# A change to a kernel

A Trainium2 kernel in raw Bass. Each change is traced through the code before it is run; then its result is given, and at the end why.

## The inputs

From the reference program:

~~~python
kernel_name = 'mk_prb_d1_jaxref_r8_197b30'
_drawn_inputs = setup_inputs
def setup_inputs(seed: int=0):
    np.random.seed(seed)
    _w = jnp.asarray
    def _L0_attn_setup():
        import jax, jax.numpy as jnp
        import numpy as np
        import math
        HIDDEN = 128
        HEADS = 16
        HEAD_DIM = HIDDEN // HEADS
        key = jax.random.key(seed)
        ks = jax.random.split(key, 7)
        B, S = (2, 256)
        scale = 1.0 / math.sqrt(HIDDEN)
        return {'x': jax.random.normal(ks[0], (B, S, HIDDEN), dtype=jnp.float32), 'Wq': jax.random.normal(ks[1], (HIDDEN, HIDDEN), dtype=jnp.float32) * scale, 'Wk': jax.random.normal(ks[2], (HIDDEN, HIDDEN), dtype=jnp.float32) * scale, 'Wv': jax.random.normal(ks[3], (HIDDEN, HIDDEN), dtype=jnp.float32) * scale, 'Wo': jax.random.normal(ks[4], (HIDDEN, HIDDEN), dtype=jnp.float32) * scale, 'quantum_phase': jax.random.normal(ks[5], (HEADS, HEAD_DIM), dtype=jnp.float32), 'quantum_amplitude': jnp.ones((HEADS, HEAD_DIM), dtype=jnp.float32)}
    _L0_attn_in = _L0_attn_setup()
    def _L0_ffn_setup():
        import jax, jax.numpy as jnp
        import numpy as np
        TOP_K = 2
        key = jax.random.key(seed)
        k1, k2, k3, k4 = jax.random.split(key, 4)
        B, S, H, F, E = (2, 256, 128, 352, 8)
        hidden_states = jax.random.normal(k1, (B, S, H), dtype=jnp.float32)
        wqkv = jax.random.normal(k2, (3 * E, H), dtype=jnp.float32) * 0.02
        w1 = jax.random.normal(k3, (E, 2 * F, H), dtype=jnp.float32) * 0.02
        w2 = jax.random.normal(k4, (E, H, F), dtype=jnp.float32) * 0.02
        return {'hidden_states': hidden_states, 'wqkv': wqkv, 'w1': w1, 'w2': w2}
    _L0_ffn_in = _L0_ffn_setup()
    _d = {'L0_attn_x': _L0_attn_in['x'], 'L0_attn_Wq': _L0_attn_in['Wq'], 'L0_attn_Wk': _L0_attn_in['Wk'], 'L0_attn_Wv': _L0_attn_in['Wv'], 'L0_attn_Wo': _L0_attn_in['Wo'], 'L0_attn_quantum_phase': _L0_attn_in['quantum_phase'], 'L0_attn_quantum_amplitude': _L0_attn_in['quantum_amplitude'], 'L0_ffn_wqkv': _L0_ffn_in['wqkv'], 'L0_ffn_w1': _L0_ffn_in['w1'], 'L0_ffn_w2': _L0_ffn_in['w2']}
    _x0 = _d['L0_attn_x']
    _d['L0_attn_x'] = jax.random.normal(jax.random.fold_in(jax.random.key(seed), 1), (1, 2048, 128), dtype=_x0.dtype)
    del _x0
    return _d
def setup_inputs(seed=0):
    import zlib
    import numpy as np
    out = dict(_drawn_inputs(seed))
    spreads = {'L0_attn_quantum_amplitude': (1.0, 0.6)}
    factors = {'L0_attn_Wq': 3.564,
     'L0_attn_Wk': 3.18,
     'L0_attn_quantum_phase': 3.175,
     'L0_ffn_wqkv': 8.0,
     'L0_ffn_w1': 8.0,
     'L0_ffn_w2': 8.0}
    for name, (base, spread) in spreads.items():
        noise = np.random.default_rng([zlib.crc32(name.encode()), seed]).standard_normal(out[name].shape)
        drawn = base * np.exp(spread * noise) if base else spread * noise
        out[name] = jnp.asarray(drawn.astype(out[name].dtype))
    for name, factor in factors.items():
        out[name] = (out[name] * factor).astype(out[name].dtype)
    return out
~~~

## The kernel

This version passes the check below. Parts that the changes do not touch are left out, as marked.

~~~python
from contextlib import ExitStack
import numpy as np
import concourse.bass as bass
from concourse import mybir
F32 = mybir.dt.float32
BF16 = mybir.dt.bfloat16
F16 = mybir.dt.float16
ALU = mybir.AluOpType
ACT = mybir.ActivationFunctionType
AX = mybir.AxisListType.X
P = 128
S = 2048
DM = 128
H = 16
D = 8
E = 8
F = 352
NT = S // P
CW = 512
NC = S // CW
FCH = [(0, 128), (128, 128), (256, 96)]
NF = len(FCH)
TILES = (2 * S + E * (P - 1)) // P
GROUP = 4
GROUPS = -(-TILES // GROUP)
ROW_PAIRS = -(-TILES // 2)
FP = NF * P
WITH_PLACE = DM + 4
# ... lines 29 to 35 stand in the diff
SCORE_TILES = H * PER_HEAD
QUADS = PER_HEAD // NC
HALVES = 2
# ... lines 39 to 67 stand in the diff
PI_A = 6.28125
PI_B = float(np.float32(2.0 ** -20 * np.floor((TWO_PI - PI_A) * 2.0 ** 20)))
PI_C = float(TWO_PI - PI_A - PI_B)
ROUND = 12582912.0
# ... lines 72 to 78 stand in the diff
MOST = 1e33
ONES = 3
STAGES = 4
OPERAND = 64.0
SHIFT_STEP = 2048.0
TO_SHIFT = OPERAND * OPERAND / SHIFT_STEP
ABOVE = 30.0 / ISQ8 * TO_SHIFT
def build(nc, x, Wq, Wk, Wv, Wo, phase, amp, wqkv, w1, w2, ident_in, desc_in, cs_in, sel_in, tri_in, below_in, count_in, heads_in, earlier_in, of_head_in, places_in, out):
# ... lines 87 to 96 left out
    with ExitStack() as ctx:
        def sb(name, shape, dt):
            return ctx.enter_context(nc.sbuf_tensor(name, shape, dt))
        def sem(name):
# ... lines 101 to 109 stand in the diff
        parts_f32 = store[:].bitcast(F32)
        gathered = parts_f32[:, 3 * S:5 * S].rearrange("p (t r d) -> p t r d", r=2, d=DM)
        total = gathered[:, :, 0, :]
        staged = parts_f32[:, 0:STAGES * (2 * F + FP)].rearrange("p (a n) -> p a n", a=STAGES)
# ... lines 114 to 121 left out
        ident = sb("ident", [P, P], F32)
# ... lines 123 to 126 left out
        ones = sb("ones", [P, P], F32)
# ... lines 128 to 132 left out
        earlier = sb("earlier_h", [1, H, H], F32)
# ... lines 134 to 146 left out
        wqkvT = sb("wqkvT", [P, 3 * E], F32)
# ... lines 148 to 154 left out
        mix = sb("mix", [P, NT, 3 * E], F32)
# ... lines 156 to 160 left out
        tokens = sb("tokens", [P, E], F32)
        slot_of = gate[:, 3, :, :]
        tri = sb("tri", [P, P], F32)
        below = sb("below", [P, E, E], F32)
        count = sb("count", [1, TILES, E], F32)
        tiles_of = sb("tiles_of", [P, 6, E], F32)
        before = sb("before", [P, E, E], F32)
# ... lines 168 to 184 left out
        vh = sb("vh", [P, 2, NT, 32], F32)
        qa = [sb(f"qa{i}", [P, S], F16) for i in range(2)]
        ka = sb("ka", [P, 2 + EXACT, HALF], F16)
        m4 = sb("m4", [P, EXACT * NT, 2], F32)
        mx = sb("mx", [P, EXACT * NT], F32)
        shift = sb("shift", [P, 2, P], F16)
        exact_shift = sb("exact_shift", [EXACT * NT, P], F16)
        osb = sb("osb", [P, CW], F32)
# ... lines 193 to 197 left out
        whole_mx = sb("whole_mx", [P, NT], F32)
        whole_shift = sb("whole_shift", [NT, P], F32)
# ... lines 200 to 206 stand in the diff
        route_ld, head_ld = sem("route_ld"), sem("head_ld")
        dve_step, var_ready, sd_ready, xn_ready = (sem(n) for n in ("dve_step", "var_ready", "sd_ready", "xn_ready"))
# ... lines 209 to 212 left out
        chosen_ready, rank_ps, slot_ready, owner_ready, zeros_ready, rows_ready, zeros_wr, scattered = (
            sem(n) for n in ("chosen_ready", "rank_ps", "slot_ready", "owner_ready", "zeros_ready", "rows_ready", "zeros_wr", "scattered"))
        norm_parts, kmean_ready = sem("norm_parts"), sem("kmean_ready")
        proj_ps, rot_ready, v_ps, v_ready, ones_ready = (sem(n) for n in ("proj_ps", "rot_ready", "v_ps", "v_ready", "ones_ready"))
        x_kept, paired_ready = sem("x_kept"), sem("paired_ready")
        hi_ready, parts_ready, scratch_wr = (sem(n) for n in ("hi_ready", "parts_ready", "scratch_wr"))
        square_ps, square_ready, other_ready, order_ready = (
            sem(n) for n in ("square_ps", "square_ready", "other_ready", "order_ready"))
        squared_ready, norms_ps, reach_ready, reach_ps, reach_row = (
            sem(n) for n in ("squared_ready", "norms_ps", "reach_ready", "reach_ps", "reach_row"))
        other_ps, shift_ready, shift_wr = (sem(n) for n in ("other_ps", "shift_ready", "shift_wr"))
# ... lines 224 to 235 left out
        m_ready, m_reduced, mx_ready, mxT_ready, exact_shift_ready = (
            sem(n) for n in ("m_ready", "m_reduced", "mx_ready", "mxT_ready", "exact_shift_ready"))
        o_copied, o_turned, rden_ready, attn_ready = (sem(n) for n in ("o_copied", "o_turned", "rden_ready", "attn_ready"))
# ... lines 239 to 245 left out
        block = ctx.enter_context(nc.Block())
        def after(eng, signal, value):
            if not (isinstance(value, int) and value <= 0):
                eng.wait_ge(signal, value)
# ... lines 250 to 261 left out
        def tiles_of_quad(q):
            return range(NC * q, NC * q + NC)
        def groups_for(n):
            whole, rest = divmod(n, RING)
# ... lines 266 to 303 stand in the diff
            return range(2 * r, min(2 * r + 2, SCORE_GROUPS))
        def load_operands(eng, h, q, k, half, loaded):
            def one(ap):
                return ap.rearrange("o a r n -> (o a r) n")
            at = 64 * half
            cols = slice(HALF * half, HALF * half + HALF)
            eng.dma_start(q[at + 1:at + 1 + ROWS, :], one(scratch[0, bass.ds(h, 1), 0:1, :, :])).then_inc(loaded, 16)
            eng.dma_start(q[at + 1 + ROWS:at + KQ, :], one(scratch[0, bass.ds(h, 1), :, :, :])).then_inc(loaded, 16)
            eng.dma_start(k[at + 1:at + 1 + 2 * ROWS, :], one(scratch[1, bass.ds(h, 1), :, :, cols])).then_inc(loaded, 16)
            eng.dma_start(k[at + 1 + 2 * ROWS:at + KQ, :], one(scratch[1, bass.ds(h, 1), 0:1, :, cols])).then_inc(loaded, 16)
# ... lines 314 to 317 left out
        def _(sp):
            for i in range(4):
                sp.dma_start(acc[:, 4 * i:4 * i + 4, :], x_v[:, 4 * i:4 * i + 4, :]).then_inc(x_in[i], 16)
            sp.dma_start(ident[:], ident_in).then_inc(ident_ld, 16)
# ... lines 322 to 395 left out
            sp.wait_ge(scratch_wr, 4 * 16)
            sp.wait_ge(rows_ready, 1)
# ... lines 398 to 405 left out
            sp.wait_ge(xt_ready, NC)
            sp.dma_start(kept_x, xnT[:, 0:S]).then_inc(x_kept, 16)
            for r, _, _ in rounds():
                m, step = expert_step(r)
# ... lines 410 to 412 left out
                        sp.wait_ge(score_ready, issued)
                        load_head(p)
# ... lines 415 to 421 stand in the diff
                    load_rows(1)
# ... lines 423 to 431 stand in the diff
                            load_operands(sp, h, qe[:, i, :], ka[:, 2 + i, :], half, exact_ld)
                if step == 1 and m + STAGES - 1 < TILES:
                    stage_weights(m + STAGES - 1)
                if step == 1 and m % 2 == 1 and m // 2 + 2 < ROW_PAIRS:
# ... lines 436 to 465 left out
        def _(pool):
            nc.gpsimd.memset(vh[:], 0.0).then_inc(zeros_ready, 1)
            nc.gpsimd.memset(vaug[:], 1.0).then_inc(ones_ready, 1)
            nc.gpsimd.memset(ka[:], SHIFT_STEP).then_inc(rows_ready, 1)
            nc.gpsimd.memset(before_t[:], 0.0).then_inc(ones_ready, 1)
            nc.gpsimd.memset(ones[:], 1.0).then_inc(ones_ready, 1)
            pool.wait_ge(wmat_ld, 4 * 16)
            nc.gpsimd.tensor_tensor(squared_w[:], wmat[:, 0:2, :], wmat[:, 0:2, :], ALU.mult).then_inc(squared_ready, 1)
            for c in range(NC):
# ... lines 475 to 478 left out
                nc.gpsimd.tensor_tensor(paired_x[:, CW * c:CW * c + CW], xnT[:, CW * c:CW * c + CW], xnT[:, CW * c + 1:CW * c + CW + 1],
                                        ALU.add).then_inc(paired_ready, 1)
            def head_values(p):
# ... lines 482 to 484 left out
                nc.gpsimd.tensor_copy(vh[:, p % 2, :, 0:D + 1], vaug[:, bass.ds(h, 1), :, :].rearrange("p o t d -> p (o t) d")).then_inc(vh_ready, 1)
            def scatter_result(m):
                if m == 0:
                    pool.wait_ge(rows_of_ready, 1)
# ... lines 489 to 494 stand in the diff
            pool.wait_ge(order_ready, 1)
            head_values(0)
            head_values(1)
            pool.wait_ge(xn_ready, NT)
            pool.wait_ge(slot_ready, 1)
            pool.wait_ge(placed, 4)
            def scatter_rows(j):
# ... lines 502 to 516 stand in the diff
                if w in result_at:
                    scatter_result(result_at[w])
        @block.scalar
        def _(act):
            for src, at in ((phase, 0), (amp, 1)):
                act.dma_start(ang[:, at, :], src).then_inc(phase_ld, 16)
# ... lines 523 to 525 left out
            nc.scalar.copy(wqkvT[:], ps[:, 2, 0:3 * E]).then_inc(wqkv_ready, 1)
            act.wait_ge(ang_ready, 1)
            nc.scalar.activation(ang[:, 5, :], ang[:, 4, :], ACT.Sin, scale=0.5).then_inc(sin_ready, 1)
            for c in range(NC):
                act.wait_ge(xt_ps, c + 1)
                nc.scalar.copy(xnT[:, CW * c:CW * c + CW], ps[:, c % 2, :]).then_inc(xt_ready, 1)
            act.wait_ge(xt_ready, 1)
            nc.scalar.copy(xnT[:, S:S + 1], xnT[:, 0:1]).then_inc(wrap_ready, 1)
            act.wait_ge(ident_ld, 16)
            nc.scalar.activation(warm[:], ident[:, 0:1], ACT.Sqrt)
# ... lines 536 to 542 stand in the diff
            def square(i):
                if i < 2:
# ... lines 545 to 549 left out
            def other_of(g):
                heads_of = slice(HALF_HEADS * g, HALF_HEADS * g + HALF_HEADS)
                act.wait_ge(square_ready, g + 1)
# ... lines 553 to 611 left out
        def _(dve):
            chain = [0]
            def then(ins):
                chain[0] += 1
                ins.then_inc(dve_step, 1)
                dve.wait_ge(dve_step, chain[0])
# ... lines 618 to 660 left out
            def key_weights(g):
                dve.wait_ge(const_ld, 3 * 16)
                dve.wait_ge(norm_parts, 2 * g + 2)
                nc.vector.tensor_scalar(sel16[:, g, :], sel[:], square_sum[:, 2 * g + 1:2 * g + 2], 1.0 / S,
                                        ALU.mult, ALU.mult).then_inc(kmean_ready, 1)
            def mean_squares(g):
                heads_of = slice(HALF_HEADS * g, HALF_HEADS * g + HALF_HEADS)
                dve.wait_ge(square_ps, g + 1)
                nc.vector.tensor_copy(mean_square[:, :, heads_of],
                                      ps[:, FIRST_BANKS[g], 0:NT * HALF_HEADS].rearrange("p (t h) -> p t h", t=NT)).then_inc(square_ready, 1)
            def shifts(g):
                dve.wait_ge(other_ps, g + 1)
                nc.vector.tensor_scalar(shift[:, g, :], ps[:, SIDE_BANK, P:2 * P], -TO_SHIFT, None, ALU.mult).then_inc(shift_ready, 1)
# ... lines 674 to 705 left out
            def order_rest():
                first_half = rank[:, 0, 0:HALF_HEADS]
                then(nc.vector.tensor_tensor(first_half, first_half, chosen[:, 1, :], ALU.mult))
                then(nc.vector.scalar_tensor_tensor(first_half, chosen[:, 0, :], -1.0, first_half, ALU.mult, ALU.add))
                place(H)
                order_heads(EARLY, H, H)
# ... lines 712 to 727 left out
            def over_j(ap):
                return ap.unsqueeze(3).to_broadcast([P, NT, E, E])
            def over_e(ap):
                return ap.unsqueeze(2).to_broadcast([P, NT, E, E])
            def by_token(ap):
# ... lines 733 to 739 stand in the diff
                dve.wait_ge(gexp_out, 1)
                then(nc.vector.tensor_reduce(gate[:, 1, :, :], pair[:], AX, ALU.add))
                then(nc.vector.tensor_tensor(pair[:], pair[:], over_e(mix[:, :, 2 * E:3 * E]), ALU.mult))
                then(nc.vector.tensor_reduce(gate[:, 2, :, :], pair[:], AX, ALU.add))
# ... lines 744 to 758 left out
                nc.vector.tensor_reduce(tokens[:], before_t[:, 0, 8:8 + NT, :].rearrange("p t e -> p e t"), AX, ALU.add).then_inc(chosen_ready, 1)
                for i in range(4):
                    then(nc.vector.tensor_tensor(before_t[:, (i + 1) % 2, 8:8 + NT, :], before_t[:, i % 2, 8:8 + NT, :],
                                                 before_t[:, i % 2, 8 - (1 << i):8 - (1 << i) + NT, :], ALU.add))
# ... lines 763 to 774 stand in the diff
                nc.vector.tensor_copy(slot[:], slot_f[:]).then_inc(slot_ready, 1)
                then(nc.vector.tensor_tensor(tiles_of[0:1, 5, :], tiles_of[0:1, 3, :], tiles_of[0:1, 2, :], ALU.add))
                then(nc.vector.tensor_tensor(ended[:], count[:], tiles_of[0:1, 5, :].unsqueeze(1).to_broadcast([1, TILES, E]), ALU.is_ge))
# ... lines 778 to 781 left out
            def rows_out(m):
                dve.wait_ge(xg_ld[m // 2 % 2], (m // 4 + 1) * 4 * 16)
                after(dve, g_ready, m - 1)
                nc.vector.transpose(xgT[:, m % 2, :], xg[:, m % 4, :]).then_inc(xgT_ready, 1)
            def take_a(m):
# ... lines 787 to 789 left out
                nc.vector.scalar_tensor_tensor(turned_gate[:, k, :], turned_gate[:, k, :], 1.0, ps[:, SIDE_BANK, 0:FP],
                                               ALU.add, ALU.mult).then_inc(a_taken, 1)
            def take_g(m):
                k = m % 2
                dve.wait_ge(g_ready, m + 1)
                dve.wait_ge(a_taken, m + 1)
                after(dve, y_ready, m - 1)
                nc.vector.scalar_tensor_tensor(hidT[:, k, :, :].rearrange("p f s -> p (f s)"), turned_gate[:, k, :], 0.5,
                                               ps[:, SIDE_BANK, 0:FP], ALU.mult, ALU.mult).then_inc(hidT_ready, 1)
            def result_out(m):
                dve.wait_ge(y_ready, m + 1)
                after(dve, y_wr[m % 4], m // 4 * 16)
                nc.vector.tensor_scalar(y[:, m % 4, :], ps[:, SIDE_BANK, FP:FP + DM], weight_of[:, m:m + 1], None,
                                        ALU.mult).then_inc(y_copied, 1)
# ... lines 804 to 826 left out
            def add_results():
                dve.wait_ge(results_ld, 4 * 16)
                for r in range(2):
                    for q in range(4):
                        if r == 1:
                            dve.wait_ge(y_added, q + 1)
                        here = acc[:, 4 * q:4 * q + 4, :]
                        nc.vector.tensor_tensor(here, here, gathered[:, 4 * q:4 * q + 4, r, :], ALU.add).then_inc(y_added, 1)
# ... lines 835 to 841 stand in the diff
                dve.wait_ge(o_copied, p + 1)
                after(dve, attn_ready, p)
                after(dve, sums_kept, p)
                nc.vector.transpose(osbT[:], osb[:]).then_inc(o_turned, 1)
                dve.wait_ge(o_turned, p + 1)
                nc.vector.tensor_copy(weight_sums[:, p, :], turned[:, :, D]).then_inc(sums_kept, 1)
# ... lines 848 to 894 stand in the diff
                    dve.wait_ge(rot_ready, 12 + r - LATE_AT)
                    rotate(12 + r - LATE_AT)
                if r in PARTS_AT:
                    dve.wait_ge(rot_ready, 16)
# ... lines 899 to 907 stand in the diff
            then(nc.vector.tensor_scalar(in_range[:, 0, :], all_sums, LEAST, None, ALU.is_ge))
            then(nc.vector.scalar_tensor_tensor(in_range[:, 1, :], all_sums, MOST, in_range[:, 0, :], ALU.is_le, ALU.mult))
            nc.vector.tensor_reduce(fine[:], in_range[:, 1, :], AX, ALU.add).then_inc(fine_ready, 1)
            def add_attention(r, q):
                dve.wait_ge(fin_ps, 4 * r + q + 1)
                nc.vector.tensor_tensor(total[:, 4 * q:4 * q + 4, :], acc[:, 4 * q:4 * q + 4, :],
                                        ps[:, SUM_BANKS[q], :].rearrange("p (t d) -> p t d", t=4), ALU.add).then_inc(fin_ready, 1)
# ... lines 915 to 952 left out
        def _(pe):
            pe.wait_ge(ident_ld, 16)
            pe.wait_ge(const_ld, 3 * 16)
            nc.tensor.transpose(ps[:, 2, 0:3 * E], wqkv_sb[:], ident[0:3 * E, 0:3 * E]).then_inc(wqkv_ps, 1)
            def turn_x(c):
                if c >= 2:
                    pe.wait_ge(xt_ready, c - 1)
                for k in range(4):
                    pe.wait_ge(xn_ready, 4 * c + k + 1)
                    ins = nc.tensor.transpose(ps[:, c % 2, P * k:P * k + P], xn[:, 4 * c + k, :], ident[:])
                ins.then_inc(xt_ps, 1)
            def rotate(n):
# ... lines 965 to 967 left out
                    pe.wait_ge(xt_ready, max(c + 1, n + 1))
# ... lines 969 to 975 stand in the diff
                                           xnT[:, CW * c:CW * c + CW], start=True, stop=True, tile_position=(0, 64 * half))
                ins.then_inc(proj_ps, 1)
            def values(t):
                if t % 4 == 0:
# ... lines 980 to 986 stand in the diff
            def square_sums(g):
                pe.wait_ge(norm_parts, 2 * g + 2)
                pe.wait_ge(kmean_ready, g + 1)
                for t in range(NT):
                    at = t * HALF_HEADS
                    ins = nc.tensor.matmul(ps[:, FIRST_BANKS[g], at:at + HALF_HEADS], squares[2 * g][:, P * t:P * t + P], sel16[:, g, :],
                                           start=True, stop=True)
                ins.then_inc(square_ps, 1)
            def turn_other(g):
                pe.wait_ge(other_ready, g + 1)
                nc.tensor.transpose(ps[:, SIDE_BANK, P:2 * P],
                                    other[:, HALF_HEADS * g:HALF_HEADS * g + HALF_HEADS, :].rearrange("p h t -> p (h t)"),
                                    ident[:]).then_inc(other_ps, 1)
            def column_norms():
                pe.wait_ge(squared_ready, 1)
                pe.wait_ge(ones_ready, ONES)
                for which in range(2):
                    ins = nc.tensor.matmul(ps[:, SIDE_BANK, which:which + 1], squared_w[:, which, :], ones[:, 0:1], start=True, stop=True)
                ins.then_inc(norms_ps, 1)
            def sum_by_head():
                pe.wait_ge(reach_ready, 1)
# ... lines 1008 to 1022 stand in the diff
            pe.wait_ge(wqkv_ready, 1)
# ... lines 1024 to 1045 left out
            pe.wait_ge(shift_ready, 1)
            for t in range(NT):
                mix_tokens(t)
            def widen(m, b, ready):
# ... lines 1050 to 1055 stand in the diff
                after(pe, y_copied, m)
                if b == 1:
                    pe.wait_ge(a_taken, m + 1)
                for f, (f0, n) in enumerate(FCH):
                    for c in range(0, n, 32):
                        ins = nc.tensor.matmul(ps[c:c + 32, SIDE_BANK, P * f:P * f + P],
                                               w1_of[m % STAGES][:, F * b + f0 + c:F * b + f0 + c + 32],
                                               xgT[:, m % 2, :], start=True, stop=True, tile_position=(0, c))
                ins.then_inc(ready, 1)
            def result(m):
                pe.wait_ge(hidT_ready, m + 1)
                after(pe, y_copied, m)
                for f, (f0, n) in enumerate(FCH):
                    for c in range(0, P, 32):
                        ins = nc.tensor.matmul(ps[c:c + 32, SIDE_BANK, FP:FP + DM], hidT[0:n, m % 2, f, c:c + 32],
                                               w2_of[m % STAGES][0:n, f, :], start=f == 0, stop=f == NF - 1, tile_position=(0, c))
                ins.then_inc(y_ready, 1)
            def expert_work(r):
                m, step = expert_step(r)
# ... lines 1075 to 1107 left out
            def scores(g):
                after(pe, exp_done, g - 1)
                for n in group_tiles(g):
                    p, o, c, b = tile_at(n)
                    if n % PER_HEAD == 0 and p < PLAIN:
                        pe.wait_ge(aug_ld[p % 2], (p // 2 + 1) * 10 * 16)
                    elif n % PER_HEAD == 0:
                        pe.wait_ge(exact_shift_ld, EXACT * 2 * 16)
                    q, k = operands(p)
                    at = 64 * b
                    ins = nc.tensor.matmul(ps[:, bank_of(n), :], k[at:at + KQ, P * o:P * o + P], q[at:at + KQ, CW * c:CW * c + CW],
                                           start=True, stop=True, tile_position=(at, 0))
                ins.then_inc(score_ready, 1)
            def weighted_values(u):
                w, half = u // HALVES, u % HALVES
                p, k = w // QUADS, w % QUADS
                tiles = tiles_of_quad(w)
# ... lines 1125 to 1188 stand in the diff
                for n in range(16):
                    i, c = n // NC, n % NC
                    g, which = i // 2, i % 2
                    after(pe, w_rot, n - 1)
                    for half in range(2):
                        ins = nc.tensor.matmul(ps[64 * half:64 * half + 64, n % 2, :], wmat[:, which, 64 * g:64 * g + 64],
                                               whole_x[:, CW * c:CW * c + CW], start=True, stop=True, tile_position=(0, 64 * half))
                    ins.then_inc(w_proj, 1)
                with pe.Fori(0, H) as h:
                    pe.wait_ge(whole_ld, h * 32 + 32)
                    pe.wait_ge(w_rows, h * 2 + 3)
                    for i in range(NT):
                        if i > 0:
                            pe.wait_ge(w_taken, h * NT + i)
                        for c in range(NC):
                            ins = nc.tensor.matmul(ps[:, c, :], whole_q[:, P * i:P * i + P], whole_k[:, CW * c:CW * c + CW], start=True, stop=True)
                        ins.then_inc(w_max, 1)
                    pe.wait_ge(w_taken, h * NT + NT)
                    nc.tensor.transpose(ps[0:NT, 5, 0:P], whole_mx[:], ident[:]).then_inc(w_mxT, 1)
                    pe.wait_ge(w_shift_ld, h * 16 + 16)
                    for t in range(NT):
                        for c in range(NC):
                            ins = nc.tensor.matmul(ps[:, c, :], whole_k[:, P * t:P * t + P], whole_q[:, CW * c:CW * c + CW], start=True, stop=True)
                        ins.then_inc(w_score, 1)
                        pe.wait_ge(w_exp, h * NT + (t + 1))
                        for c in range(NC):
                            ins = nc.tensor.matmul(ps[32 * c:32 * c + 32, 4, :], vh[:, 0, t, :], probs[:, c, :],
# ... lines 1216 to 1224 left out
def kernel(**inputs):
# ... lines 1226 to 1257 left out
    for name, a in arrays.items():
        args.append(nc.dram_tensor(name, a.shape, mybir.dt.from_np(a.dtype), kind="ExternalInput").ap())
# ... lines 1260 to 1263 left out
~~~

## The check

Each version is built for the chip and then run in the instruction-level simulator with its race detector on. The run must end, and the outputs must be finite and agree with the reference within bounds. A version can fail by a data race, a semaphore race, a deadlock, NaN or inf, wrong values, a read of memory that it has not written, or a refusal by the build. The simulator fills memory that was never written with NaN and refuses most reads of bytes that still belong to an earlier tile.

## Change 1, to the kernel above

~~~diff
--- before.py
+++ after.py
@@ -29,7 +29,7 @@
 ROWS = 2 * D
 KQ = 1 + 3 * ROWS
 HALF = S // 2
-LARGE_GROUP, SMALL_GROUP = 3, 2
+LARGE_GROUP, SMALL_GROUP = 4, 2
 RING = LARGE_GROUP + SMALL_GROUP
 PROBS = 3 * RING
 PER_HEAD = NT * NC
@@ -39,29 +39,30 @@
 HW = CW // HALVES
 SCORE_GROUPS = 2 * (SCORE_TILES // RING) + -(-(SCORE_TILES % RING) // LARGE_GROUP)
 ROUNDS = -(-SCORE_TILES // RING)
-SIDE_BANK = 5
+SIDE_BANK = 6
 FIRST_BANKS = (4, SIDE_BANK)
-O_BANKS = (6, 7)
+V_BANKS = (7, 5)
+O_BANK = 7
 EXACT = 2
 PLAIN = H - EXACT
 JOBS = EXACT * NT * 2
-FIRST_JOB_HEAD = 4
-JOBS_A_HEAD = 8
-JOB_QUAD = 4
 PAIR_EXP_AT = 0
-TOP_EXP_AT = 7
-RANK_AT = 7
-GATES_AT = 8
-SECOND_AT = 22
-EXPERTS_AT = 37
+TOP_EXP_AT = 6
+RANK_AT = 6
+GATES_AT = 7
+LATE_AT = 9
+ORDER_AT = 12
+PARTS_AT = (13, 14)
+SQUARES_AT = (15, 16)
+SECOND_AT = 17
+JOBS_AT = 20
+JOBS_DONE = JOBS_AT + 26
+EXPERTS_AT = JOBS_DONE
 SCATTER_AT = 11
-ROUNDS_A_TILE = 4
-LATE_AT = 10
-PARTS_AT = (15, 17)
-SQUARES_AT = (19, 20)
+ROUNDS_A_TILE = 3
 HALF_HEADS = H // 2
 EARLY = HALF_HEADS - EXACT
-EXACT_AT = 156
+EXACT_AT = JOBS_DONE + 2
 ADD_AT = 12
 ISQ8 = float(1.0 / np.sqrt(D))
 TWO_PI = 2.0 * np.pi
@@ -72,7 +73,7 @@
 PI_DOWN = 3.1415925
 LOWEST = -3.0e38
 EPS = 1e-5
-PROJ_BANKS = (2, 3, 0, 1, 2, 3, 0, 1, 2, 3, 0, 1, 7, 5, 7, 5)
+PROJ_BANKS = (2, 3, 0, 1, 2, 3, 0, 1, 2, 3, 0, 1) + 4 * (SIDE_BANK,)
 SUM_BANKS = (4, 6, 5, 0)
 SPREAD = 4.3
 LEAST = float(np.exp(-62.0))
@@ -101,9 +102,10 @@
             return ctx.enter_context(nc.semaphore(name))
         acc = sb("acc", [P, NT, DM], F32)
         xnT = sb("xnT", [P, S + 1], F32)
-        big = sb("big", [P, 4, S], F32)
+        probs_store = sb("big", [P, PROBS * CW], F32)
+        big = probs_store[:, 0:4 * S].rearrange("p (a n) -> p a n", a=4)
         whole_rotated = [big[:, i, :] for i in range(4)]
-        probs = big[:].rearrange("p a n -> p (a n)").rearrange("p (a n) -> p a n", n=CW)
+        probs = probs_store[:].rearrange("p (a n) -> p a n", n=CW)
         store = sb("store", [P, 10 * S], F16)
         parts = store[:, 0:8 * S].rearrange("p (a b n) -> p a b n", a=4, b=2)
         attn = xnT[:, 0:S].rearrange("p (t d) -> p t d", d=DM)
@@ -200,7 +202,8 @@
         attnT = sb("attnT", [P, NT * WITH_PLACE], F32)
         xn_placed = attnT[:].rearrange("p (t d) -> p t d", d=WITH_PLACE)
         xn = xn_placed[:, :, 0:DM]
-        qe = attnT[:, 0:S].bitcast(F16).rearrange("p (a n) -> p a n", a=EXACT)
+        qe_store = sb("qe", [P, S], F32)
+        qe = qe_store[:].bitcast(F16).rearrange("p (a n) -> p a n", a=EXACT)
         ps = ctx.enter_context(nc.psum_tensor("ps", [P, 8, CW], F32))
         x_in = [sem(f"x_in{i}") for i in range(4)]
         ident_ld, const_ld, wmat_ld, phase_ld, cs_ld = (sem(n) for n in ("ident_ld", "const_ld", "wmat_ld", "phase_ld", "cs_ld"))
@@ -266,38 +269,35 @@
             return 2 * whole + -(-rest // LARGE_GROUP)
         def quads_for(n):
             return (n - 1) // NC + 1
-        def job_in(half, k):
-            r, i = k // NT, k % NT
-            return r, i, half
+        def job_at(j):
+            return j // (2 * NT), j // 2 % NT, j % 2
         def near_keys(ap, i):
             first = (i - 2 + i % 2) // 2 % 4
             blocks = ap.rearrange("p (a n) -> p a n", n=2 * P)
             return blocks[:, 0::3, :] if first == 3 else blocks[:, first:first + 2, :]
-        def jobs_before(p):
-            return min(max(p - FIRST_JOB_HEAD, 0) * JOBS_A_HEAD, JOBS)
+        def jobs_of_round(r):
+            at = r - JOBS_AT
+            if at < 0:
+                return range(0)
+            first = 2 * at + (at + 1) // 2
+            return range(min(first, JOBS), min(first + 2 + (at + 1) % 2, JOBS))
         def expert_step(r):
             m, step = divmod(r - EXPERTS_AT, ROUNDS_A_TILE)
             return (m, step) if 0 <= m <= TILES and step < 3 else (None, None)
         def result_round(m):
             return EXPERTS_AT + ROUNDS_A_TILE * (m + 1)
+        def up_to(done, wanted):
+            head_ends = (done // (QUADS * HALVES) + 1) * QUADS * HALVES
+            return range(done, max(min(wanted, head_ends), done))
         def rounds():
-            done, j, taken = 0, 0, [0, 0]
+            done = 0
             for r in range(ROUNDS + 1):
-                w = done // HALVES
-                jobs, p = [], w // QUADS
-                wanted = jobs_before(p + 1) - j if w % QUADS >= JOB_QUAD else 0
-                half = (RING * r + 1) % 2
-                for _ in range(min(wanted, 2 if wanted > (QUADS - w % QUADS) * NC // RING else 1)):
-                    if taken[half] == JOBS // 2:
-                        half = 1 - half
-                    jobs.append((p, j, *job_in(half, taken[half])))
-                    taken[half] += 1
-                    j += 1
                 ready = min(RING * r, SCORE_TILES) // NC * HALVES
-                even = (RING * HALVES * r - NC) // NC
-                pieces = range(done, max(ready if r == ROUNDS else min(ready, even), done))
-                done = pieces.stop
-                yield r, jobs, pieces
+                early = up_to(done, min(ready, 3 * r - 2))
+                late = up_to(early.stop, ready if r == ROUNDS else min(ready, 3 * r - 1))
+                done = late.stop
+                yield r, early, late
+            assert done == H * QUADS * HALVES
         def quads_in(pieces):
             return [u // HALVES for u in pieces if u % HALVES == HALVES - 1]
         def groups_of_round(r):
@@ -415,7 +415,7 @@
                 if r - 1 in PARTS_AT:
                     for part in range(2):
                         store_part(2 + PARTS_AT.index(r - 1), part)
-                if r == SECOND_AT + 3:
+                if r == SECOND_AT + 2:
                     store_shifts(1)
                 if r == EXPERTS_AT - 2:
                     load_rows(0)
@@ -423,9 +423,10 @@
                     for first in range(STAGES - 1):
                         stage_weights(first)
                     sp.dma_start(carried[:], slots_x[0:TILES * P, DM:WITH_PLACE].rearrange("(n p) k -> p n k", p=P)).then_inc(carried_ld, 16)
-                if r == EXPERTS_AT:
+                if r == SECOND_AT:
                     sp.wait_ge(rows_ready, 2)
                     sp.wait_ge(order_ready, 2)
+                    sp.wait_ge(scratch_wr, 8 * 16)
                     for i in range(EXACT):
                         h = sp.value_load(head_order[0:1, PLAIN + i:PLAIN + i + 1], min_val=0, max_val=H - 1)
                         for half in range(2):
@@ -489,6 +490,7 @@
                 pool.wait_ge(y_copied, m + 1)
                 nc.gpsimd.indirect_dma_start(results, bass.IndirectOffsetOnAxis(ap=row_of[:, m:m + 1], axis=0),
                                              y[:, m % 4, :], None).then_inc(y_wr[m % 4], 16)
+            nc.gpsimd.memset(qe_store[:], 0.0).then_inc(rows_ready, 1)
             pool.wait_ge(v_ready, 4)
             pool.wait_ge(ones_ready, ONES)
             pool.wait_ge(zeros_wr, GROUPS * GROUP // 5 * 16)
@@ -502,15 +504,12 @@
                 r, t = j // NT, j % NT
                 nc.gpsimd.indirect_dma_start(slots_x, bass.IndirectOffsetOnAxis(ap=slot[:, r, t:t + 1], axis=0),
                                              xn_placed[:, t, :], None).then_inc(scattered, 16)
-            result_at = {RING * result_round(m) // NC + 1: m for m in range(TILES)}
+            result_at = {RING * (result_round(m) + 1) // NC + 1: m for m in range(TILES)}
             for w in range(SCATTER_AT, H * QUADS):
                 i = w - SCATTER_AT
                 if i < 2 * NT:
                     pool.wait_ge(pv_done, w * HALVES)
                     scatter_rows(i)
-                if i == 2 * NT:
-                    pool.wait_ge(scattered, 2 * NT * 16)
-                    nc.gpsimd.memset(qe[:], 0.0).then_inc(rows_ready, 1)
                 if w % QUADS == 0 and w // QUADS + 1 < H:
                     pool.wait_ge(pv_done, w * HALVES)
                     head_values(w // QUADS + 1)
@@ -536,7 +535,7 @@
             def values(q):
                 act.wait_ge(v_ps, q + 1)
                 nc.scalar.copy(vaug[:, :, 4 * q:4 * q + 4, 0:D],
-                               ps[:, 6 + q % 2, :].rearrange("p (t h d) -> p h t d", t=4, h=H)).then_inc(v_ready, 1)
+                               ps[:, V_BANKS[q % 2], :].rearrange("p (t h d) -> p h t d", t=4, h=H)).then_inc(v_ready, 1)
             def high_part(i):
                 act.wait_ge(rot_ready, 4 * (i + 1))
                 nc.scalar.copy(parts[:, i, 0, :], rotated[i]).then_inc(hi_ready, 1)
@@ -733,7 +732,7 @@
                 return ap.unsqueeze(2).to_broadcast([P, NT, E])
             def choose():
                 dve.wait_ge(mix_ps, 1)
-                then(nc.vector.tensor_copy(mix[:], ps[:, 5, 0:NT * 3 * E].rearrange("p (t n) -> p t n", t=NT)))
+                then(nc.vector.tensor_copy(mix[:], ps[:, SIDE_BANK, 0:NT * 3 * E].rearrange("p (t n) -> p t n", t=NT)))
                 then(nc.vector.tensor_tensor(pair[:], over_j(mix[:, :, 0:E]), over_e(mix[:, :, E:2 * E]), ALU.mult))
                 then(nc.vector.tensor_reduce(gate[:, 0, :, :], pair[:], AX, ALU.max))
                 nc.vector.tensor_tensor(pair[:], pair[:], over_j(gate[:, 0, :, :]), ALU.subtract).then_inc(gexp_in, 1)
@@ -763,12 +762,12 @@
             def assign_slots():
                 dve.wait_ge(rank_ps, 1)
                 dve.wait_ge(route_ld, 4 * 16)
-                then(nc.vector.tensor_scalar(tiles_of[:, 0, :], ps[:, 5, FP + E:FP + 2 * E], 1.0 / P, 0.5 - 0.5 / P, ALU.mult, ALU.add))
+                then(nc.vector.tensor_scalar(tiles_of[:, 0, :], ps[:, SIDE_BANK, FP + E:FP + 2 * E], 1.0 / P, 0.5 - 0.5 / P, ALU.mult, ALU.add))
                 then(nc.vector.tensor_scalar(tiles_of[:, 1, :], tiles_of[:, 0, :], ROUND, None, ALU.add))
                 then(nc.vector.tensor_scalar(tiles_of[:, 2, :], tiles_of[:, 1, :], ROUND, None, ALU.subtract))
                 then(nc.vector.tensor_tensor(before[:], below[:], tiles_of[:, 2, :].unsqueeze(1).to_broadcast([P, E, E]), ALU.mult))
                 then(nc.vector.tensor_reduce(tiles_of[:, 3, :], before[:], AX, ALU.add))
-                then(nc.vector.scalar_tensor_tensor(tiles_of[:, 4, :], tiles_of[:, 3, :], float(P), ps[:, 5, FP:FP + E], ALU.mult, ALU.add))
+                then(nc.vector.scalar_tensor_tensor(tiles_of[:, 4, :], tiles_of[:, 3, :], float(P), ps[:, SIDE_BANK, FP:FP + E], ALU.mult, ALU.add))
                 then(nc.vector.tensor_tensor(slot_of, before_t[:, 0, 7:7 + NT, :], tiles_of[:, 4, :].unsqueeze(1).to_broadcast([P, NT, E]), ALU.add))
                 then(nc.vector.tensor_tensor(gate[:, 0:2, :, :], gate[:, 5:8:2, :, :], slot_of.unsqueeze(1).to_broadcast([P, 2, NT, E]), ALU.mult))
                 then(nc.vector.tensor_reduce(slot_f[:], gate[:, 0:2, :, :], AX, ALU.add))
@@ -835,7 +834,7 @@
             def copy_out(p):
                 dve.wait_ge(pv_done, QUADS * (p + 1) * HALVES)
                 after(dve, o_turned, p)
-                nc.vector.tensor_copy(osb[:], ps[:, O_BANKS[p % 2], :]).then_inc(o_copied, 1)
+                nc.vector.tensor_copy(osb[:], ps[:, O_BANK, :]).then_inc(o_copied, 1)
             def normalise(p):
                 dve.wait_ge(order_ready, 1 if p < EARLY else 2)
                 h = dve.value_load(head_order[0:1, p:p + 1], min_val=0, max_val=H - 1)
@@ -848,47 +847,54 @@
                 nc.vector.reciprocal(rden[:], turned[:, :, D:D + 1]).then_inc(rden_ready, 1)
                 dve.wait_ge(rden_ready, p + 1)
                 nc.vector.tensor_tensor(attn[:, :, bass.ds(h * D, D)], turned[:, :, 0:D], rden[:].to_broadcast([P, NT, D]), ALU.mult).then_inc(attn_ready, 1)
-            def take_max(p, j, r, i, c):
+            def take_max(j):
+                h, i, c = job_at(j)
                 dve.wait_ge(m_ready, j + 1)
-                nc.vector.tensor_reduce(m4[:, NT * r + i, c:c + 1], ps[:, O_BANKS[(p - 1) % 2], :], AX, ALU.max).then_inc(m_reduced, 1)
-            def make_exact_shift(p):
+                nc.vector.tensor_reduce(m4[:, NT * h + i, c:c + 1], ps[:, SIDE_BANK, :], AX, ALU.max).then_inc(m_reduced, 1)
+            def make_exact_shift():
                 dve.wait_ge(m_reduced, JOBS)
                 nc.vector.tensor_reduce(mx[:], m4[:], AX, ALU.max).then_inc(mx_ready, 1)
                 dve.wait_ge(mxT_ready, 1)
-                nc.vector.tensor_scalar(exact_shift[:], ps[0:EXACT * NT, O_BANKS[(p - 1) % 2], 0:P], -1.0 / SHIFT_STEP, -ABOVE,
+                nc.vector.tensor_scalar(exact_shift[:], ps[0:EXACT * NT, SIDE_BANK, 0:P], -1.0 / SHIFT_STEP, -ABOVE,
                                         ALU.mult, ALU.add).then_inc(exact_shift_ready, 1)
-            for r, jobs, pieces in rounds():
-                m, step = expert_step(r)
-                for job in jobs:
-                    take_max(*job)
-                if r == SECOND_AT:
-                    key_weights(1)
-                    mean_squares(1)
-                if r == SECOND_AT + 2:
-                    shifts(1)
-                if r == SECOND_AT + 3:
-                    order_rest()
+            def heads_done(pieces):
                 for w in quads_in(pieces):
                     p, k = w // QUADS, w % QUADS
-                    if p >= 1 and k == 0:
-                        copy_out(p - 1)
+                    if k == QUADS - 1:
+                        copy_out(p)
                     if p == 1 and k == 2:
                         dve.wait_ge(x_kept, 16)
                     if p >= 1 and k == 2:
                         normalise(p - 1)
-                    if jobs_before(p) < JOBS and jobs_before(p + 1) == JOBS and k == QUADS - 2:
-                        make_exact_shift(p)
                     if p == H - 1 and k == ADD_AT:
                         add_results()
-                if step == 0:
-                    if m < TILES:
-                        rows_out(m)
-                    if m > 0:
-                        result_out(m - 1)
+            for r, early, late in rounds():
+                jobs = jobs_of_round(r)
+                m, step = expert_step(r - 1)
+                if step == 0 and m > 0:
+                    result_out(m - 1)
+                if step == 2 and m < TILES:
+                    take_g(m)
+                for j in jobs[0:1]:
+                    take_max(j)
+                heads_done(early)
                 if step == 1 and m < TILES:
                     take_a(m)
-                if step == 2 and m < TILES:
-                    take_g(m)
+                m, step = expert_step(r)
+                if step == 0 and m < TILES:
+                    rows_out(m)
+                for j in jobs[1:2]:
+                    take_max(j)
+                heads_done(late)
+                for j in jobs[2:3]:
+                    take_max(j)
+                if r == SECOND_AT:
+                    key_weights(1)
+                    mean_squares(1)
+                if r == SECOND_AT + 1:
+                    shifts(1)
+                if r == ORDER_AT:
+                    order_rest()
                 if r == RANK_AT:
                     assign_slots()
                 if LATE_AT <= r < LATE_AT + 4:
@@ -899,9 +905,10 @@
                     rest(2 + PARTS_AT.index(r))
                 if r == GATES_AT:
                     place_tokens()
-                if r == EXPERTS_AT + 3:
+                if r == JOBS_DONE - 1:
+                    make_exact_shift()
+                if r == EXPERTS_AT + 2:
                     rows_of_results()
-            copy_out(H - 1)
             normalise(H - 1)
             dve.wait_ge(sums_kept, H)
             all_sums = weight_sums[:].rearrange("p h t -> p (h t)")
@@ -969,7 +976,7 @@
                 elif n < 12:
                     pe.wait_ge(rot_ready, n - 3)
                 else:
-                    pe.wait_ge(rot_ready, max(n - 1, 12))
+                    pe.wait_ge(rot_ready, n)
                     pe.wait_ge(slot_ready, 1)
                 for half in range(2):
                     ins = nc.tensor.matmul(ps[64 * half:64 * half + 64, PROJ_BANKS[n], :], wmat[:, which, 64 * g:64 * g + 64],
@@ -980,7 +987,7 @@
                     pe.wait_ge(paired_ready, t // 4 + 1)
                 if t % 4 == 0 and t >= 8:
                     pe.wait_ge(v_ready, t // 4 - 1)
-                ins = nc.tensor.matmul(ps[:, 6 + t // 4 % 2, DM * (t % 4):DM * (t % 4) + DM],
+                ins = nc.tensor.matmul(ps[:, V_BANKS[t // 4 % 2], DM * (t % 4):DM * (t % 4) + DM],
                                        paired_x[:, P * t:P * t + P], wmat[:, 2, :], start=True, stop=True)
                 if t % 4 == 3:
                     ins.then_inc(v_ps, 1)
@@ -1008,15 +1015,15 @@
                 pe.wait_ge(head_ld, 3 * 16)
                 nc.tensor.matmul(ps[0:1, SIDE_BANK, 2:2 + H], reach[:, 2:3], of_head[:], start=True, stop=True).then_inc(reach_ps, 1)
             def mix_tokens(t):
-                ins = nc.tensor.matmul(ps[:, 5, 3 * E * t:3 * E * t + 3 * E], xnT[:, P * t:P * t + P], wqkvT[:], start=True, stop=True)
+                ins = nc.tensor.matmul(ps[:, SIDE_BANK, 3 * E * t:3 * E * t + 3 * E], xnT[:, P * t:P * t + P], wqkvT[:], start=True, stop=True)
                 if t == NT - 1:
                     ins.then_inc(mix_ps, 1)
             def rank_tokens():
                 pe.wait_ge(chosen_ready, 1)
                 pe.wait_ge(route_ld, 4 * 16)
                 pe.wait_ge(ones_ready, ONES)
-                nc.tensor.matmul(ps[:, 5, FP:FP + E], tri[:], tokens[:], start=True, stop=True)
-                nc.tensor.matmul(ps[:, 5, FP + E:FP + 2 * E], ones[:], tokens[:], start=True, stop=True).then_inc(rank_ps, 1)
+                nc.tensor.matmul(ps[:, SIDE_BANK, FP:FP + E], tri[:], tokens[:], start=True, stop=True)
+                nc.tensor.matmul(ps[:, SIDE_BANK, FP + E:FP + 2 * E], ones[:], tokens[:], start=True, stop=True).then_inc(rank_ps, 1)
             pe.wait_ge(wmat_ld, 4 * 16)
             turn_x(0)
             turn_x(1)
@@ -1050,6 +1057,7 @@
                 if m == 0:
                     pe.wait_ge(order_ready, 2)
                     pe.wait_ge(slot_ready, 1)
+                    pe.wait_ge(exact_shift_ready, 1)
                 pe.wait_ge(staged_ld[m % STAGES], (m // STAGES + 1) * 32)
                 pe.wait_ge(xgT_ready, m + 1)
                 after(pe, hidT_ready, m)
@@ -1125,64 +1133,63 @@
                 cols = slice(HW * half, HW * half + HW)
                 if half == 0:
                     pe.wait_ge(exp_done, groups_for(tiles[-1] + 1))
-                if u == QUADS * HALVES:
-                    pe.wait_ge(rot_ready, 16)
                 if k == 0 and half == 0:
                     pe.wait_ge(vh_ready, p + 1)
-                    after(pe, o_copied, p - 1)
-                    after(pe, m_reduced, jobs_before(p))
-                    if jobs_before(p) == JOBS:
-                        pe.wait_ge(exact_shift_ready, 1)
+                    after(pe, o_copied, p)
                 if k == 0 and half == 0:
                     return
                 if k == 0:
                     cols = slice(0, CW)
                 for n in tiles:
                     _, o, c, b = tile_at(n)
-                    ins = nc.tensor.matmul(ps[32 * c:32 * c + 32, O_BANKS[p % 2], cols], vh[:, p % 2, o + 8 * b, :],
+                    ins = nc.tensor.matmul(ps[32 * c:32 * c + 32, O_BANK, cols], vh[:, p % 2, o + 8 * b, :],
                                            probs[:, prob_of(n), cols], start=k == 0, stop=u == QUADS * HALVES * (p + 1) - 1, tile_position=(0, 32 * c))
                 ins.then_inc(pv_done, HALVES if k == 0 else 1)
-            def max_job(p, j, r, i, c):
+            def max_job(j):
+                h, i, c = job_at(j)
                 if j == 0:
                     pe.wait_ge(exact_ld, EXACT * 8 * 16)
-                pe.wait_ge(o_copied, p)
+                    pe.wait_ge(square_ready, 2)
+                    pe.wait_ge(shift_ready, 2)
                 after(pe, m_reduced, j)
                 at = 64 * c
-                nc.tensor.matmul(ps[:, O_BANKS[(p - 1) % 2], :], qe[at:at + KQ, r, P * i:P * i + P],
-                                 near_keys(ka[at:at + KQ, 2 + r, :], i), start=True, stop=True,
+                nc.tensor.matmul(ps[:, SIDE_BANK, :], qe[at:at + KQ, h, P * i:P * i + P],
+                                 near_keys(ka[at:at + KQ, 2 + h, :], i), start=True, stop=True,
                                  tile_position=(at, 0)).then_inc(m_ready, 1)
-            def turn_maxima(p):
+            def turn_maxima():
                 pe.wait_ge(mx_ready, 1)
-                nc.tensor.transpose(ps[0:EXACT * NT, O_BANKS[(p - 1) % 2], 0:P], mx[:], ident[:]).then_inc(mxT_ready, 1)
-            def between(w):
-                p, k = w // QUADS, w % QUADS
-                if jobs_before(p) < JOBS and jobs_before(p + 1) == JOBS and k == QUADS - 2:
-                    turn_maxima(p)
+                nc.tensor.transpose(ps[0:EXACT * NT, SIDE_BANK, 0:P], mx[:], ident[:]).then_inc(mxT_ready, 1)
             pe.wait_ge(wo_ready, 1)
             pe.wait_ge(rot_ready, 12)
             pe.wait_ge(v_ready, 4)
-            for r, jobs, pieces in rounds():
-                for job in jobs[:-1]:
-                    max_job(*job)
-                for g in groups_of_round(r):
+            for r, early, late in rounds():
+                jobs = jobs_of_round(r)
+                groups = groups_of_round(r)
+                for g in groups[0:1]:
                     scores(g)
-                    if g == 2 * r:
-                        for job in jobs[-1:]:
-                            max_job(*job)
+                for j in jobs[0:1]:
+                    max_job(j)
+                for u in early:
+                    weighted_values(u)
+                for g in groups[1:2]:
+                    scores(g)
+                for j in jobs[1:2]:
+                    max_job(j)
                 if r == RANK_AT:
                     rank_tokens()
                 if LATE_AT <= r < LATE_AT + 4:
                     rotate(12 + r - LATE_AT)
                 if r == SECOND_AT:
-                    pe.wait_ge(slot_ready, 1)
                     square_sums(1)
-                if r == SECOND_AT + 2:
+                if r == SECOND_AT + 1:
                     turn_other(1)
-                for u in pieces:
+                for u in late:
                     weighted_values(u)
-                    if u % HALVES == HALVES - 1:
-                        between(u // HALVES)
                 expert_work(r)
+                for j in jobs[2:3]:
+                    max_job(j)
+                if r == JOBS_DONE - 1:
+                    turn_maxima()
             project_all(0)
             def attend_whole():
                 pe.wait_ge(whole_x_ld, 16)
~~~

### Trace

1. Hunks in order.
 - Constants: groups 4+2, so RING 6 and PROBS 18; SIDE_BANK 6, V_BANKS (7,5), O_BANK 7; a new round timetable; ROUNDS_A_TILE 3.
 - PROJ_BANKS entries 12..15 become bank 6.
 - `probs_store` grows `big` from 32768 to 36864 bytes per partition.
 - `qe_store` is a new 8192 bytes, replacing the alias on `attnT`.
 - `job_at`, `jobs_of_round`, `up_to`, and `rounds()` yielding early/late pieces.
 - SP: second shift store at SECOND_AT+2; exact operands at SECOND_AT, with `scratch_wr` 8*16.
 - Pool: early `qe_store` memset, shifted `result_at`, removed `scattered` wait and late memset.
 - ACT: `V_BANKS`. DVE: bank names, single O bank, new round order.
 - PE: bank names, `rot_ready` waits, `exact_shift_ready` in `widen`, removed `rot_ready` 16 and `jobs_before` waits, new round order.

2. Space. The growth is 4096 + 8192 = 12288 bytes per partition. Many declarations are left out, so the total cannot be formed. PSUM stays at eight banks: scores on 0..5 if the unprinted `bank_of` is modulo RING, the side bank 6, output 7.

3. `rounds()`. SCORE_TILES = 1024, ROUNDS = 171, QUADS*HALVES = 32.
 - r=1: ready 2, early reaches 1, late 2.
 - r=11: ready 32, early 31, late 32, the end of head 0.
 - r=22: early 62..63, late 64. The latter is head 2's first piece.
 - r=170 ends at 509. r=171 has ready 512, early 511, late 512. The assertion of 512 holds.
 Groups number 340+1 = 341, and round 170 has one group of four, which `groups[1:2]` tolerates.

4. Can the probability ring deadlock or be overwritten? Round r reuses slots of tiles up to 6r-13. At r=17 that needs 46 pieces, and round 16 has issued 47. At r=16 it needs 42 of 44. Pieces in round r use only tiles below 6r, whose exponentials precede round r. The ACT waits are unprinted, but the issue order leaves room for them.

5. One output bank for all heads. PE starts head p after `after(pe, o_copied, p)`, meaning `copy_out(p-1)` has read bank 7. DVE calls `copy_out(p)` at k=15. In round 22 PE issues early to piece 63; DVE copies in `heads_done(early)`; only PE's late piece waits for `o_copied` 2. A segment never crosses a head because of `head_ends`, so DVE cannot be asked to wait for pieces behind its own copy. At r=33 early is capped at 96 and late goes on to 98. No cycle and no bank 7 collision.

6. Bank 7 and bank 5 also hold value projections. `pe.wait_ge(v_ready, 4)` before the rounds closes both. The removed `rot_ready` 16 wait guarded bank 7 against old late projections, which now sit in bank 6.

7. Bank 6 through time.
 - Mix is written after `shift_ready` 1; its copy precedes `chosen_ready`, which `rank_tokens` awaits.
 - Rotation 12 at r=9 waits for `slot_ready`, after all rank reads. Rotations 13..15 wait for `rot_ready` n, so each previous one is consumed; entry 15 waits for 15, supplied by DVE in round 11.
 - `square_sums(1)` at r=17 waits for `norm_parts` 4, whose printed condition for the last part needs `rot_ready` 16 (the body of `square` is left out).
 - `turn_other(1)` follows `square_ready` 2 through `other_of`; job 0 waits for `square_ready` 2 and `shift_ready` 2.

8. Does `square_sums(1)` deadlock, given DVE gives `kmean_ready` 2 only after `heads_done(late)` of round 17? Those pieces are 47..49, quads k=7 and 8: no copy-out and no `normalise`. DVE passes. In round 18, PE needs `other_ready` 2; `square_ready` 2 is already given at 17. ACT's calling round is left out; if it comes by the end of round SECOND_AT+1, all its scores were issued ahead of the transpose.

9. Jobs. At=0 gives 0..2, at=1 gives 3..4, at=2 gives 5..7, at=25 gives only 63. All 64 run in rounds 20..45. PE job order matches DVE's take order around early and late pieces; `after(pe, m_reduced, j)` serialises bank 6. `mx_ready` follows 64 reductions, then the transpose, then `exact_shift`; `widen(0)` waits for `exact_shift_ready`.

10. Who writes qe? The Pool memset gives `rows_ready` 2, which SP awaits before four loads per half; 2*2*4 DMAs match `EXACT * 8 * 16`. `scratch_wr` 8*16 covers the part stores issued at r=14 and 15; `order_ready` 2 comes at r=12. The full DMA count is the completion signal the Trainium skill's DMA page requires. EXACT_AT 48 rewrites follow the shift at 45.

11. Does `order_rest` at 12 need second-half squares? Its printed inputs are `chosen` and `rank`, fed from column norms obtained earlier; `mean_square` does not enter there. Heads from 6 on wait for order 2.

12. Experts. TILES = 39. Tile m: rows at 46+3m, a-widen the next round, g-widen the one after, result at 49+3m. DVE takes a, g and result one round later but ahead of PE's next `expert_work`, whose waits (`a_taken`, `hidT_ready`, `y_copied`) it supplies. a: DVE takes after early pieces, while PE wants it only after late. Last result is round 163, copied in 164. Pool's last `result_at` is 6*164//4+1 = 247, below 256. `add_results` comes in round 169 late, after that copy, so no cycle.

13. The dropped `scattered` wait. It guarded qe over `attnT`; qe is elsewhere now. Scatters end at w=42, round about 29, before `load_rows` at 44, whose own wait is unprinted but had to precede the old memset's consumer as well. `rows_of_results` at 48 precedes `result_out(0)` at 50.

14. `normalise(0)` overwrites `xnT` at piece 37, round 13 late. DVE's rotation 15 at round 12 has already seen PE's last `xnT` projection, and `x_kept` is awaited. This closes.

15. Final sums use banks 4, 6, 5, 0. Bank 5 is now a score bank, and the last weighted values waited for all exponentials. Bank 6's last reader, `result_out(38)`, precedes `attn_ready` 16 on DVE.

16. Weighing: no fault is found on the printed lines. The riskiest new access is the max jobs sharing bank 6 with squares, turned shifts and experts, closed by `pe.wait_ge(shift_ready, 2)`, `m_reduced` and `pe.wait_ge(exact_shift_ready, 1)`. Remaining doubt lies in unprinted ACT placement and total space. The forecast is a pass.

Verdict before the run: it passes the check (chance of passing: 77 in 100).

### Result

The version passed the check. It also gave the right result on a Trainium2 chip.

## Why change 1 passed

A near version failed with a data race:

~~~text
PsumBankConflict: PSUM bank conflict (core 0): PE WRITE(ps) and the earlier PE WRITE(ps) both use PSUM bank 6, partitions 0-31, and nothing orders them: the earlier instruction is PE instruction #461 and engine PE is only synchronized with PE instructions through #442. PSUM collision: two Tensor Engine matmuls from different row tiles (stationary operands at SBUF partitions 0 and 64, tiling mode 64x128) write the same PSUM bank quadrant (partitions 0-127 and 0-127) without ordering. The PE array runs different row tiles of one tiling mode concurrently; on trn2 this is NRT error 1004 (PSUM_COLLISION) at 4 or more fp32 columns per matmul and silently wrong sums at 1-2 columns.
[cut]
~~~

From that version to this one:

~~~diff
--- before.py
+++ after.py
@@ -272,7 +272,8 @@
         def job_at(j):
             return j // (2 * NT), j // 2 % NT, j % 2
-        def near_block(i, c):
-            block = ((i - 2 + i % 2) // 2 + c) % 4
-            return slice(2 * P * block, 2 * P * block + 2 * P)
+        def near_keys(ap, i):
+            first = (i - 2 + i % 2) // 2 % 4
+            blocks = ap.rearrange("p (a n) -> p a n", n=2 * P)
+            return blocks[:, 0::3, :] if first == 3 else blocks[:, first:first + 2, :]
         def jobs_of_round(r):
             at = r - JOBS_AT
@@ -1152,9 +1153,8 @@
                     pe.wait_ge(shift_ready, 2)
                 after(pe, m_reduced, j)
-                for half in range(2):
-                    at = 64 * half
-                    ins = nc.tensor.matmul(ps[:, SIDE_BANK, 2 * P * half:2 * P * half + 2 * P], qe[at:at + KQ, h, P * i:P * i + P],
-                                           ka[at:at + KQ, 2 + h, near_block(i, c)], start=True, stop=True, tile_position=(at, 0))
-                ins.then_inc(m_ready, 1)
+                at = 64 * c
+                nc.tensor.matmul(ps[:, SIDE_BANK, :], qe[at:at + KQ, h, P * i:P * i + P],
+                                 near_keys(ka[at:at + KQ, 2 + h, :], i), start=True, stop=True,
+                                 tile_position=(at, 0)).then_inc(m_ready, 1)
             def turn_maxima():
                 pe.wait_ge(mx_ready, 1)
~~~

The easiest break is inside `max_job`. Consecutive jobs alternate `c`, so `at = 64 * c` moves the stationary operand between SBUF partitions 0 and 64, two row tiles writing the same bank 6. The Trainium skill's PSUM page states the rule: two matmuls from different row tiles may not access one bank at the same time, and issue order on the PE does not order them.

This version issues one matmul per job, covering both key blocks through `near_keys`. `after(pe, m_reduced, j)` makes job j wait until the vector engine has reduced job j-1, so each change of row tile has a completed read between the two writes. `pe.wait_ge(shift_ready, 2)` separates job 0 from `turn_other(1)`.

The near version looped `for half in range(2)` with `at = 64 * half` and wrote both halves of bank 6 with no wait between them. Its message reports exactly that form: stationary operands at partitions 0 and 64, tiling mode 64x128, bank 6, nothing ordering them. The lines are not named, but the matmuls of `max_job` are the only writes to the bank that differ from the version that passed, and jobs are separated by `m_reduced`, so the pair is the two halves of one job. Disjoint columns do not help, since the rule goes by bank and quadrant. The kernel before the change already had the single matmul and the wait; the change moved the jobs to `SIDE_BANK` and kept both.

The trace in hindsight. The forecast was right. No step's conclusion proved false. One detail of step 8 is wrong: of pieces 47..49 in round 17, 47 and 48 are early and only 49 is late; quads k=7 and 8 still bring no copy-out and no `normalise`. Step 9 decided it: `after(pe, m_reduced, j)` serialises bank 6, and step 16 named it as the riskiest access. Recounting gives the same job ranges (0..2, 3..4, 5..7, last 63), 46 of 47 pieces at round 17, and 247 for the last `result_at`. The trace never said that jobs alternate row tiles, which is why the wait matters even between PE writes. Steps 2, 7 and 8 leaned on the unprinted `bank_of`, body of `square` and ACT round; step 13 guessed at the wait of `load_rows`. The pass settles the space total and shows no deadlock from the ACT placement.

To carry over. When max or score matmuls are moved or split, list the row tile (start partition of the stationary operand) and tiling mode of each write to a shared PSUM bank, and require a completion wait or an explicit drain between two writes from different row tiles of one tiling mode to the same PSUM bank quadrant, even on the same engine and in disjoint columns.
